# A change to a kernel

A Trainium2 kernel in raw Bass. Each change is traced through the code before it is run; then its result is given, and at the end why.

## The inputs

The reference program's inputs, by name, type and shape:

~~~text
x: float32 [64, 128, 128]
adj: int32 [64, 128, 128]
nodemask: float32 [64, 128]
L0_gnn_W_fwd: float32 [128, 128]
L0_gnn_W_bwd: float32 [128, 128]
L0_gnn_W_loop: float32 [128, 128]
L0_gnn_Wg_fwd: float32 [128, 128]
L0_gnn_Wg_bwd: float32 [128, 128]
L0_gnn_Wg_loop: float32 [128, 128]
L0_gnn_b_fwd: float32 [39, 128]
L0_gnn_b_bwd: float32 [39, 128]
L0_gnn_b_loop: float32 [1, 128]
L0_gnn_bg_fwd: float32 [39, 128]
L0_gnn_bg_bwd: float32 [39, 128]
L0_gnn_bg_loop: float32 [1, 128]
~~~

## The kernel

This version passes the check below.

~~~python
from contextlib import ExitStack
import numpy as np
import concourse.bass as bass
from concourse import mybir
F32 = mybir.dt.float32
F32R = mybir.dt.float32r
BF16 = mybir.dt.bfloat16
I32 = mybir.dt.int32
U32 = mybir.dt.uint32
ALU = mybir.AluOpType
ACT = mybir.ActivationFunctionType
AX = mybir.AxisListType
B = 64
N = 128
D = 128
R = 39
FIRST_REL = 2
EPS = 1e-5
HALF = 64
GB = 4
GROUPS = B // GB
RING = 4
ROUNDS = GROUPS // RING
WARM_UP = 12
WARM_STEP = 3
ACT_NORM = 3
STORE_LAG = 7
def gnn_resnorm_kernel(nc, x, adj, w_fwd, w_bwd, w_loop, wg_fwd, wg_bwd, wg_loop,
                       b_fwd, b_bwd, b_loop, bg_fwd, bg_bwd, bg_loop, out):
    x_g = x.rearrange("(g b) n d -> g n b d", b=GB)
    adj_g = adj.rearrange("(g b) n m -> g n b m", b=GB)
    out_g = out.rearrange("(g b) n d -> g n b d", b=GB)
    ctx = ExitStack()
    with ctx:
        def sb(name, shape, dt):
            return ctx.enter_context(nc.sbuf_tensor(name, shape, dt))
        def sem(name):
            return ctx.enter_context(nc.semaphore(name))
        def ring_sem(name):
            return [sem(f"{name}{k}") for k in range(RING)]
        ident = sb("ident", [128, 128], F32)
        shares = sb("shares", [128, 128], F32R)
        minus_half = sb("minus_half", [128, GB], F32)
        w_nat = sb("w_nat", [128, 3, D], F32)
        wg_nat = sb("wg_nat", [128, 3, D], F32)
        wgT = sb("wgT", [128, 3, D], F32)
        wcat_hi = sb("wcat_hi", [128, 2, D], F32R)
        wcat_lo = sb("wcat_lo", [128, 2, D], F32R)
        bias_f = sb("bias_f", [128, 2, D], F32)
        bias_rows = sb("bias_rows", [128, 1, 2 * D], F32R)
        warm = sb("warm", [128, 1], F32)
        x_sb = sb("x_sb", [128, RING, GB, D], F32)
        adj_sb = sb("adj_sb", [128, RING, GB, N], I32)
        mask = sb("mask", [128, RING, GB, N], F32)
        xT_hi = sb("xT_hi", [128, RING, GB * N], F32R)
        xT_lo = sb("xT_lo", [128, RING, GB * N], F32R)
        gate = sb("gate", [128, 2, GB, D], F32)
        vals = sb("vals", [128, RING, GB, D], F32)
        y = sb("y", [128, RING, GB, D], F32)
        o_sb = sb("o_sb", [128, RING, GB, D], F32)
        stats = sb("stats", [128, RING, GB, 3], F32)
        var_eps = sb("var_eps", [128, RING, GB], F32)
        neg_mean = sb("neg_mean", [128, RING, GB], F32)
        rstd = sb("rstd", [128, RING, GB], F32)
        shift = sb("shift", [128, RING, GB], F32)
        excess = sb("excess", [128, RING, GB, N], BF16)
        row_excess = sb("row_excess", [128, GROUPS], F32)
        row_max = sb("row_max", [128, 1], F32)
        all_max = sb("all_max", [1, 1], F32)
        general = sb("general", [1, 1], I32)
        wcat = sb("wcat", [128, 2, 3, D], F32)
        rel_b = sb("rel_b", [128, R, 2, D], F32)
        rel_bg = sb("rel_bg", [128, R, 2, D], F32)
        rel_id = sb("rel_id", [128, R], F32)
        gx = sb("gx", [128, D], F32)
        gadj = sb("gadj", [128, N], I32)
        gadj_pair = sb("gadj_pair", [128, 2, N], F32)
        gxT = sb("gxT", [128, N], F32)
        gh = sb("gh", [128, 2, 3, D], F32)
        gh_b = sb("gh_b", [128, 2, D], F32)
        gg_b = sb("gg_b", [128, 2, D], F32)
        ggate = sb("ggate", [128, 2, D], F32)
        gvals = sb("gvals", [128, 2, D], F32)
        gmask = sb("gmask", [128, 2, N], F32)
        gy = sb("gy", [128, D], F32)
        gbn = sb("gbn", [128, 6], F32)
        gmv = sb("gmv", [128, 2], F32)
        gve = sb("gve", [128, 1], F32)
        grstd = sb("grstd", [128, 1], F32)
        go = sb("go", [128, D], F32)
        xT_ps = [ctx.enter_context(nc.psum_tensor(f"xT_ps{i}", [128, 512], F32)) for i in range(2)]
        hg_ps = [ctx.enter_context(nc.psum_tensor(f"hg_ps{i}", [128, GB, 2, D], F32)) for i in range(2)]
        sum_ps = [ctx.enter_context(nc.psum_tensor(f"sum_ps{i}", [128, GB, D], F32)) for i in range(2)]
        weights_in = sem("weights_in")
        bias_in = sem("bias_in")
        ident_cleared = sem("ident_cleared")
        ident_ready = sem("ident_ready")
        const_ready = sem("const_ready")
        wT_done = sem("wT_done")
        wT_copied = sem("wT_copied")
        wprod_done = sem("wprod_done")
        wcat_step = sem("wcat_step")
        bias_step = sem("bias_step")
        x_in = ring_sem("x_in")
        adj_in = ring_sem("adj_in")
        mask_ready = ring_sem("mask_ready")
        adj_tested = ring_sem("adj_tested")
        xT_done = ring_sem("xT_done")
        hi_ready = ring_sem("hi_ready")
        lo_ready = ring_sem("lo_ready")
        hg_done = ring_sem("hg_done")
        gate_ready = ring_sem("gate_ready")
        vals_ready = ring_sem("vals_ready")
        sums_done = ring_sem("sums_done")
        y_ready = ring_sem("y_ready")
        stats_ready = ring_sem("stats_ready")
        rstd_step = sem("rstd_step")
        shift_ready = ring_sem("shift_ready")
        o_ready_act = ring_sem("o_ready_act")
        o_ready_dve = ring_sem("o_ready_dve")
        stored = ring_sem("stored")
        waits_apart = sem("waits_apart")
        row_max_ready = sem("row_max_ready")
        row_max_T = sem("row_max_T")
        all_max_ready = sem("all_max_ready")
        general_ready = sem("general_ready")
        g_weights_in = sem("g_weights_in")
        g_rel_in = sem("g_rel_in")
        g_rel_id = sem("g_rel_id")
        g_wT_done = sem("g_wT_done")
        g_wT_copied = sem("g_wT_copied")
        g_wprod_done = sem("g_wprod_done")
        g_wcat_ready = sem("g_wcat_ready")
        g_in = sem("g_in")
        g_adj_f = sem("g_adj_f")
        g_T_done = sem("g_T_done")
        g_T_ready = sem("g_T_ready")
        g_h_done = sem("g_h_done")
        g_h_copied = sem("g_h_copied")
        g_loop_biased = sem("g_loop_biased")
        g_loop_h_biased = sem("g_loop_h_biased")
        g_loop_gate = sem("g_loop_gate")
        g_loop_vals = sem("g_loop_vals")
        g_loop_sum = sem("g_loop_sum")
        g_biased = sem("g_biased")
        g_h_biased = sem("g_h_biased")
        g_gate = sem("g_gate")
        g_vals = sem("g_vals")
        g_rel_sum = sem("g_rel_sum")
        g_stat = sem("g_stat")
        g_rstd = sem("g_rstd")
        g_o = sem("g_o")
        g_stored = sem("g_stored")
        def run_slots(eng, slot, lag, peeled=1):
            for s in range(peeled * RING):
                slot(s // RING, s % RING)
            with eng.Fori(peeled, ROUNDS) as rnd:
                for k in range(RING):
                    slot(rnd, k)
            for s in range(lag):
                slot(ROUNDS + s // RING, s % RING)
        def at(rnd, k, back):
            q = (k - back) // RING
            if isinstance(rnd, int) and not 0 <= rnd + q < ROUNDS:
                return None
            return (k - back) % RING, (rnd + q if q else rnd)
        def wait(eng, sems, group, unit=1):
            if group is not None:
                k, rnd = group
                eng.wait_ge(sems[k], (rnd + 1) * unit)
        def wait_apart(eng, one, value):
            eng.wait_ge(one, value)
            eng.sem_inc(waits_apart, 1)
        def act_norm(rnd, k):
            return GB // 2 if isinstance(rnd, int) and rnd == ROUNDS and k == RING - 1 else ACT_NORM
        def wait_all_stored(eng):
            for k in range(RING):
                eng.wait_ge(stored[k], 16 * ROUNDS)
        block = ctx.enter_context(nc.Block())
        @block.sync
        def _(sp):
            sp.dma_start(w_nat[:, 0, :], w_loop).then_inc(weights_in, 16)
            sp.dma_start(wg_nat[:, 0, :], wg_loop).then_inc(weights_in, 16)
            def slot(rnd, k):
                here = at(rnd, k, 0)
                if here is not None:
                    group = rnd * RING + k
                    if at(rnd, k, RING) is not None:
                        wait_apart(sp, adj_tested[k], rnd)
                        wait_apart(sp, mask_ready[k], rnd)
                        sp.dma_start(adj_sb[:, k, :, :], adj_g[group]).then_inc(adj_in[k], 16)
                        wait_apart(sp, y_ready[k], rnd)
                    if not (isinstance(rnd, int) and group == 0):
                        sp.dma_start(x_sb[:, k, :, :], x_g[group]).then_inc(x_in[k], 16)
                    if at(rnd, k, RING) is None:
                        sp.dma_start(adj_sb[:, k, :, :], adj_g[group]).then_inc(adj_in[k], 16)
                back = at(rnd, k, STORE_LAG)
                if back is not None:
                    j = back[0]
                    wait_apart(sp, o_ready_act[j], back[1] + 1)
                    wait_apart(sp, o_ready_dve[j], back[1] + 1)
                    sp.dma_start(out_g[back[1] * RING + j], o_sb[:, j, :, :]).then_inc(stored[j], 16)
            run_slots(sp, slot, STORE_LAG, peeled=2)
            wait_all_stored(sp)
            sp.wait_ge(general_ready, 1)
            with sp.If(sp.value_load(general[0:1, 0:1]) != 0):
                for i, w in ((1, w_fwd), (2, w_bwd)):
                    sp.dma_start(w_nat[:, i, :], w).then_inc(g_weights_in, 16)
                for i, w in ((1, wg_fwd), (2, wg_bwd)):
                    sp.dma_start(wg_nat[:, i, :], w).then_inc(g_weights_in, 16)
                for i, (b, bg) in enumerate(((b_fwd, bg_fwd), (b_bwd, bg_bwd))):
                    sp.dma_start(rel_b[:, :, i, :], b.partition_broadcast(128)).then_inc(g_rel_in, 16)
                    sp.dma_start(rel_bg[:, :, i, :], bg.partition_broadcast(128)).then_inc(g_rel_in, 16)
                with sp.Fori(0, B) as b:
                    sp.dma_start(gx[:, :], x[b]).then_inc(g_in, 16)
                    sp.dma_start(gadj[:, :], adj[b]).then_inc(g_in, 16)
                    sp.wait_ge(g_o, b + 1)
                    sp.dma_start(out[b], go[:, :]).then_inc(g_stored, 16)
                    wait_apart(sp, g_stored, 16 * (b + 1))
        @block.gpsimd
        def _(pool):
            pool.memset(ident[:, :], 0.0).then_inc(ident_cleared, 1)
            pool.memset(shares[:, :].bitcast(F32), 1.0 / HALF).then_inc(const_ready, 1)
            pool.memset(minus_half[:, :], -0.5).then_inc(const_ready, 1)
            pool.wait_ge(ident_cleared, 1)
            pool.affine_select(out=ident[:, :], in_=ident[:, :], compare_op=ALU.not_equal, fill=1.0,
                               base=0, pattern=[[-1, 128]], channel_multiplier=1).then_inc(ident_ready, 1)
            pool.wait_ge(const_ready, 2)
            def rstd_of(rnd, k):
                wait_apart(pool, stats_ready[k], rnd + 1)
                pool.tensor_scalar(var_eps[:, k, :], stats[:, k, :, 2], 1.0 / D, EPS, ALU.mult, ALU.add)
                pool.tensor_scalar(neg_mean[:, k, :], stats[:, k, :, 1], -1.0, 0.0, ALU.mult, ALU.add)\
                    .then_inc(rstd_step, 1)
                step = 2 * (rnd * RING + k)
                pool.wait_ge(rstd_step, step + 1)
                pool.tensor_tensor(rstd[:, k, :], var_eps[:, k, :], minus_half[:, :], ALU.pow)\
                    .then_inc(rstd_step, 1)
                pool.wait_ge(rstd_step, step + 2)
                pool.tensor_tensor(shift[:, k, :], neg_mean[:, k, :], rstd[:, k, :], ALU.mult)\
                    .then_inc(shift_ready[k], 1)
            def slot(rnd, k):
                here = at(rnd, k, 0)
                if here is not None:
                    wait(pool, sums_done, at(rnd, k, RING))
                    wait_apart(pool, adj_in[k], 16 * (rnd + 1))
                    pool.tensor_scalar(mask[:, k, :, :], adj_sb[:, k, :, :], 1.0, 0.0, ALU.mult, ALU.add)\
                        .then_inc(mask_ready[k], 1)
                back = at(rnd, k, 3)
                if back is not None:
                    rstd_of(back[1], back[0])
            run_slots(pool, slot, 3)
            wait_all_stored(pool)
            pool.wait_ge(general_ready, 1)
            with pool.If(pool.value_load(general[0:1, 0:1]) != 0):
                pool.iota(rel_id[:, :], pattern=[[1, R]], base=FIRST_REL, channel_multiplier=0,
                          allow_small_or_imprecise_dtypes=True).then_inc(g_rel_id, 1)
                with pool.Fori(0, B) as b:
                    wait_apart(pool, g_in, 32 * (b + 1))
                    pool.tensor_copy(gadj_pair[:, 1, :], gadj[:, :]).then_inc(g_adj_f, 1)
                    wait_apart(pool, g_stat, 3 * b + 3)
                    pool.tensor_scalar(gve[:, :], gmv[:, 1:2], EPS, 1.0, ALU.add, ALU.mult).then_inc(g_rstd, 1)
                    pool.wait_ge(g_rstd, 2 * b + 1)
                    pool.tensor_tensor(grstd[:, :], gve[:, :], minus_half[:, 0:1], ALU.pow).then_inc(g_rstd, 1)
        @block.tensor
        def _(pe):
            def keep_busy(n):
                for _ in range(n):
                    pe.transpose(hg_ps[1][:, 0, 0, :], ident[:, :], ident[:, :])
            def transpose_x(group, k):
                wait(pe, x_in, group, 16)
                for b in range(GB):
                    t = pe.transpose(xT_ps[k % 2][:, b * N:(b + 1) * N], x_sb[:, k, b, :], ident[:, :])
                t.then_inc(xT_done[k], 1)
            pe.wait_ge(ident_ready, 1)
            keep_busy(WARM_UP)
            pe.wait_ge(weights_in, 32)
            pe.transpose(sum_ps[0][:, 0, :], w_nat[:, 0, :], ident[:, :])
            pe.transpose(sum_ps[0][:, 1, :], wg_nat[:, 0, :], ident[:, :]).then_inc(wT_done, 1)
            transpose_x((0, 0), 0)
            pe.wait_ge(wT_copied, 1)
            pe.matmul(sum_ps[1][:, 0, :], w_nat[:, 0, :], wgT[:, 0, :], start=True, stop=True)\
                .then_inc(wprod_done, 1)
            def start_with_bias(k):
                for b in range(0, GB, 2):
                    pe.matmul(hg_ps[k % 2][:, b:b + 2, :, :].rearrange("p b a d -> p b (a d)"), shares[:, :],
                              bias_rows[:, :, :].broadcast_to([128, 2, 2 * D]), start=True, stop=True)
            def project(k, graphs):
                for b in graphs:
                    for xT, w in ((xT_hi, wcat_hi), (xT_hi, wcat_lo), (xT_lo, wcat_hi)):
                        mm = pe.matmul(hg_ps[k % 2][:, b, :, :], xT[:, k, b * N:(b + 1) * N], w[:, :, :],
                                       start=False, stop=True, skip_group_check=True)
                return mm
            def aggregate(group, k):
                wait(pe, mask_ready, group)
                wait(pe, vals_ready, group)
                for b in range(GB):
                    mm = pe.matmul(sum_ps[k % 2][:, b, :], mask[:, k, b, :], vals[:, k, b, :],
                                   start=True, stop=True)
                mm.then_inc(sums_done[k], 1)
            def slot(rnd, k):
                here, projected, summed = at(rnd, k, 0), at(rnd, k, 1), at(rnd, k, 2)
                j = (k - 1) % RING
                early = isinstance(rnd, int) and rnd == 0 and k < 2
                def transpose_here():
                    if here is not None:
                        wait(pe, lo_ready, at(rnd, k, 2))
                        transpose_x(here, k)
                if early and k:
                    transpose_here()
                if projected is not None:
                    if early:
                        pe.wait_ge(bias_step, 2)
                        pe.wait_ge(wcat_step, 4)
                    wait(pe, vals_ready, at(rnd, k, 3))
                    start_with_bias(j)
                    wait(pe, lo_ready, projected)
                    project(j, range(0, 2))
                if not early:
                    transpose_here()
                if projected is not None:
                    project(j, range(2, 3))
                if summed is not None:
                    wait(pe, y_ready, at(rnd, k, 4))
                    aggregate(summed, summed[0])
                if projected is not None:
                    project(j, range(3, 4)).then_inc(hg_done[j], 1)
            run_slots(pe, slot, 2)
            pe.wait_ge(row_max_ready, 1)
            pe.transpose(xT_ps[0][0:1, 0:128], row_max[:, 0:1], ident[:, :]).then_inc(row_max_T, 1)
            wait_all_stored(pe)
            pe.wait_ge(general_ready, 1)
            with pe.If(pe.value_load(general[0:1, 0:1]) != 0):
                pe.wait_ge(g_weights_in, 64)
                for i in range(3):
                    pe.transpose(xT_ps[0][:, i * 128:(i + 1) * 128], w_nat[:, i, :], ident[:, :])
                for i in range(3):
                    t = pe.transpose(xT_ps[1][:, i * 128:(i + 1) * 128], wg_nat[:, i, :], ident[:, :])
                t.then_inc(g_wT_done, 1)
                pe.wait_ge(g_wT_copied, 1)
                for i in range(3):
                    mm = pe.matmul(sum_ps[0][:, i, :], w_nat[:, i, :], wgT[:, i, :], start=True, stop=True)
                mm.then_inc(g_wprod_done, 1)
                pe.wait_ge(g_wcat_ready, 2)
                with pe.Fori(0, B) as b:
                    pe.wait_ge(g_adj_f, b + 1)
                    pe.transpose(xT_ps[0][:, 0:128], gx[:, :], ident[:, :])
                    pe.transpose(xT_ps[0][:, 128:256], gadj_pair[:, 1, :], ident[:, :]).then_inc(g_T_done, 1)
                    pe.wait_ge(g_T_ready, b + 1)
                    for i in range(2):
                        mm = pe.matmul(hg_ps[i][:, 0:2, :, :].rearrange("p b a d -> p (b a d)")[:, 0:3 * D],
                                       gxT[:, :], wcat[:, i, :, :], start=True, stop=True)
                    mm.then_inc(g_h_done, 1)
                    pe.wait_ge(g_loop_vals, b + 1)
                    pe.matmul(sum_ps[0][:, 0, :], gmask[:, 0, :], gvals[:, 0, :], start=True, stop=False,
                              skip_group_check=True).then_inc(g_loop_sum, 1)
                    with pe.Fori(0, R) as r:
                        pe.wait_ge(g_vals, b * R + r + 1)
                        for i in range(2):
                            mm = pe.matmul(sum_ps[0][:, 0, :], gmask[:, i, :], gvals[:, i, :], start=False,
                                           stop=False, skip_group_check=True)
                        mm.then_inc(g_rel_sum, 1)
        @block.scalar
        def _(act):
            act.dma_start(x_sb[:, 0, :, :], x_g[0]).then_inc(x_in[0], 16)
            act.dma_start(bias_f[:, 0, :], b_loop.partition_broadcast(128)).then_inc(bias_in, 16)
            act.dma_start(bias_f[:, 1, :], bg_loop.partition_broadcast(128)).then_inc(bias_in, 16)
            act.wait_ge(ident_ready, 1)
            act.activation(warm[:, :], ident[:, 0:1], ACT.Sigmoid)
            def normalise(group, graphs):
                j = group[0]
                for b in graphs:
                    a = act.activation(o_sb[:, j, b, :], y[:, j, b, :], ACT.Identity,
                                       bias=shift[:, j, b:b + 1], scale=rstd[:, j, b:b + 1])
                return a
            def slot(rnd, k):
                here = at(rnd, k, 0)
                if here is not None:
                    wait(act, xT_done, here)
                    wait(act, hg_done, at(rnd, k, RING))
                    act.activation(xT_hi[:, k, :], xT_ps[k % 2][:, :], ACT.Copy).then_inc(hi_ready[k], 1)
                normalised = at(rnd, k, 4)
                if normalised is not None:
                    wait(act, shift_ready, normalised)
                    wait(act, stored, at(rnd, k, 4 + RING), 16)
                    normalise(normalised, range(act_norm(rnd, k) - 1))
                back = at(rnd, k, 1)
                if back is not None:
                    j = back[0]
                    wait(act, hg_done, back)
                    wait(act, vals_ready, at(rnd, k, 3))
                    act.activation(gate[:, j % 2, :, :], hg_ps[j % 2][:, :, 1, :], ACT.Sigmoid)\
                        .then_inc(gate_ready[j], 1)
                if normalised is not None:
                    last = act_norm(rnd, k) - 1
                    normalise(normalised, range(last, last + 1)).then_inc(o_ready_act[normalised[0]], 1)
                if here is not None:
                    wait(act, adj_in, here, 16)
                    group = rnd * RING + k
                    act.activation(excess[:, k, :, :], adj_sb[:, k, :, :].bitcast(U32), ACT.Relu, bias=-1.0,
                                   accum_out=row_excess[:, bass.ds(group, 1)]).then_inc(adj_tested[k], 1)
            run_slots(act, slot, 4, peeled=2)
            wait_all_stored(act)
            act.wait_ge(general_ready, 1)
            with act.If(act.value_load(general[0:1, 0:1]) != 0):
                with act.Fori(0, B) as b:
                    act.wait_ge(g_loop_biased, b + 1)
                    act.activation(ggate[:, 0, :], gg_b[:, 0, :], ACT.Sigmoid).then_inc(g_loop_gate, 1)
                    with act.Fori(0, R) as r:
                        act.wait_ge(g_biased, b * R + r + 1)
                        act.activation(ggate[:, :, :], gg_b[:, :, :], ACT.Sigmoid).then_inc(g_gate, 1)
        @block.vector
        def _(dve):
            dve.wait_ge(wT_done, 1)
            dve.tensor_copy(wgT[:, 0, :], sum_ps[0][:, 1, :]).then_inc(wT_copied, 1)
            def split_weights(part, ps, step):
                dve.tensor_copy(wcat_hi[:, part, :], ps).then_inc(wcat_step, 1)
                dve.wait_ge(wcat_step, step + 1)
                dve.tensor_tensor(wcat_lo[:, part, :], ps, wcat_hi[:, part, :].bitcast(F32), ALU.subtract)\
                    .then_inc(wcat_step, 1)
            split_weights(0, sum_ps[0][:, 0, :], 0)
            dve.wait_ge(bias_in, 32)
            dve.tensor_copy(bias_rows[:, 0, :], bias_f[:, :, :].rearrange("p a d -> p (a d)"))\
                .then_inc(bias_step, 1)
            dve.wait_ge(bias_step, 1)
            dve.tensor_tensor(bias_rows[HALF:128, 0, :], bias_f[HALF:128, :, :].rearrange("p a d -> p (a d)"),
                              bias_rows[HALF:128, 0, :].bitcast(F32), ALU.subtract).then_inc(bias_step, 1)
            dve.wait_ge(wprod_done, 1)
            split_weights(1, sum_ps[1][:, 0, :], 2)
            def slot(rnd, k):
                here = at(rnd, k, 0)
                if here is not None:
                    wait(dve, hg_done, at(rnd, k, RING))
                    wait(dve, hi_ready, here)
                    dve.tensor_tensor(xT_lo[:, k, :], xT_ps[k % 2][:, :], xT_hi[:, k, :].bitcast(F32), ALU.subtract)\
                        .then_inc(lo_ready[k], 1)
                summed = at(rnd, k, 2)
                if summed is not None:
                    j = summed[0]
                    wait(dve, sums_done, summed)
                    wait(dve, o_ready_act, at(rnd, k, 2 + RING))
                    wait(dve, o_ready_dve, at(rnd, k, 2 + RING))
                    dve.scalar_tensor_tensor(out=y[:, j, :, :], in0=sum_ps[j % 2][:, :, :], scalar=0.0,
                                             in1=x_sb[:, j, :, :], op0=ALU.max, op1=ALU.add)\
                        .then_inc(y_ready[j], 1)
                back = at(rnd, k, 1)
                if back is not None:
                    j = back[0]
                    wait(dve, gate_ready, back)
                    wait(dve, sums_done, at(rnd, k, 1 + RING))
                    dve.tensor_tensor(vals[:, j, :, :], hg_ps[j % 2][:, :, 0, :], gate[:, j % 2, :, :], ALU.mult)\
                        .then_inc(vals_ready[j], 1)
                if summed is not None:
                    j = summed[0]
                    wait(dve, y_ready, summed)
                    for b in range(0, GB, 2):
                        st = dve.bn_stats(stats[:, j, b:b + 2, :].rearrange("p b s -> p (b s)"),
                                          y[:, j, b:b + 2, :].rearrange("p b d -> p d b"))
                    st.then_inc(stats_ready[j], 1)
                back = at(rnd, k, 4)
                if back is not None:
                    j = back[0]
                    wait_apart(dve, shift_ready[j], back[1] + 1)
                    if at(rnd, k, 4 + RING) is not None:
                        wait_apart(dve, stored[j], 16 * back[1])
                    for b in range(act_norm(rnd, k), GB):
                        ts = dve.tensor_scalar(o_sb[:, j, b, :], y[:, j, b, :], rstd[:, j, b:b + 1],
                                               shift[:, j, b:b + 1], ALU.mult, ALU.add)
                    ts.then_inc(o_ready_dve[j], 1)
            run_slots(dve, slot, 4, peeled=2)
            wait(dve, adj_tested, (RING - 1, ROUNDS - 1))
            dve.tensor_reduce(row_max[:, :], row_excess[:, :], AX.X, ALU.max).then_inc(row_max_ready, 1)
            dve.wait_ge(row_max_T, 1)
            dve.tensor_reduce(all_max[:, :], xT_ps[0][0:1, 0:128], AX.X, ALU.max).then_inc(all_max_ready, 1)
            dve.wait_ge(all_max_ready, 1)
            dve.tensor_scalar(general[:, :], all_max[:, :], 0.0, None, ALU.is_gt).then_inc(general_ready, 1)
            wait_all_stored(dve)
            dve.wait_ge(general_ready, 1)
            with dve.If(dve.value_load(general[0:1, 0:1]) != 0):
                dve.wait_ge(g_wT_done, 1)
                dve.tensor_copy(wgT[:, :, :], xT_ps[1][:, 0:3 * D].rearrange("p (a d) -> p a d", a=3))\
                    .then_inc(g_wT_copied, 1)
                dve.tensor_copy(wcat[:, 0, :, :], xT_ps[0][:, 0:3 * D].rearrange("p (a d) -> p a d", a=3))\
                    .then_inc(g_wcat_ready, 1)
                dve.wait_ge(g_wprod_done, 1)
                dve.tensor_copy(wcat[:, 1, :, :], sum_ps[0][:, 0:3, :]).then_inc(g_wcat_ready, 1)
                dve.wait_ge(g_rel_in, 64)
                dve.wait_ge(g_rel_id, 1)
                with dve.Fori(0, B) as b:
                    dve.wait_ge(g_T_done, b + 1)
                    dve.tensor_copy(gxT[:, :], xT_ps[0][:, 0:128])
                    dve.tensor_copy(gadj_pair[:, 0, :], xT_ps[0][:, 128:256]).then_inc(g_T_ready, 1)
                    dve.wait_ge(g_h_done, b + 1)
                    for i in range(2):
                        cp = dve.tensor_copy(gh[:, i, :, :], hg_ps[i][:, 0:2, :, :]
                                             .rearrange("p b a d -> p (b a) d")[:, 0:3, :])
                    cp.then_inc(g_h_copied, 1)
                    dve.wait_ge(g_h_copied, b + 1)
                    dve.tensor_tensor(gg_b[:, 0, :], gh[:, 1, 0, :], bias_f[:, 1, :], ALU.add)\
                        .then_inc(g_loop_biased, 1)
                    dve.tensor_tensor(gh_b[:, 0, :], gh[:, 0, 0, :], bias_f[:, 0, :], ALU.add)\
                        .then_inc(g_loop_h_biased, 1)
                    dve.tensor_scalar(gmask[:, 0, :], gadj_pair[:, 1, :], 1.0, None, ALU.is_equal)
                    dve.wait_ge(g_loop_gate, b + 1)
                    dve.wait_ge(g_loop_h_biased, b + 1)
                    dve.tensor_tensor(gvals[:, 0, :], gh_b[:, 0, :], ggate[:, 0, :], ALU.mult)\
                        .then_inc(g_loop_vals, 1)
                    dve.wait_ge(g_T_ready, b + 1)
                    wait_apart(dve, g_loop_sum, b + 1)
                    with dve.Fori(0, R) as r:
                        dve.tensor_tensor(gg_b[:, :, :], gh[:, 1, 1:3, :], rel_bg[:, r, :, :], ALU.add)\
                            .then_inc(g_biased, 1)
                        dve.tensor_tensor(gh_b[:, :, :], gh[:, 0, 1:3, :], rel_b[:, r, :, :], ALU.add)\
                            .then_inc(g_h_biased, 1)
                        dve.tensor_scalar(gmask[:, :, :], gadj_pair[:, :, :], rel_id[:, bass.ds(r, 1)], None,
                                          ALU.is_equal)
                        dve.wait_ge(g_gate, b * R + r + 1)
                        dve.wait_ge(g_h_biased, b * R + r + 1)
                        dve.tensor_tensor(gvals[:, :, :], gh_b[:, :, :], ggate[:, :, :], ALU.mult)\
                            .then_inc(g_vals, 1)
                        dve.wait_ge(g_rel_sum, b * R + r + 1)
                    dve.scalar_tensor_tensor(out=gy[:, :], in0=sum_ps[0][:, 0, :], scalar=0.0, in1=gx[:, :],
                                             op0=ALU.max, op1=ALU.add).then_inc(g_stat, 1)
                    dve.wait_ge(g_stat, 3 * b + 1)
                    dve.bn_stats(gbn[:, :], gy[:, :]).then_inc(g_stat, 1)
                    wait_apart(dve, g_stat, 3 * b + 2)
                    dve.bn_aggr(gmv[:, :], gbn[:, :]).then_inc(g_stat, 1)
                    dve.wait_ge(g_rstd, 2 * b + 2)
                    dve.tensor_scalar(go[:, :], gy[:, :], gmv[:, 0:1], grstd[:, 0:1], ALU.subtract, ALU.mult)\
                        .then_inc(g_o, 1)
_INS = ["x", "adj"] + [f"L0_gnn_{p}_{d}" for p in ("W", "Wg", "b", "bg") for d in ("fwd", "bwd", "loop")]
def kernel(**inputs):
    import concourse.bacc as bacc
    from concourse.bass_utils import run_bass_kernel_spmd
    nc = bacc.Bacc("TRN2", target_bir_lowering=False, num_devices=1)
    arrays, args = {}, []
    for name in _INS:
        a = np.ascontiguousarray(inputs[name])
        arrays[f"in_{name}"] = a
        args.append(nc.dram_tensor(f"in_{name}", a.shape, mybir.dt.from_np(a.dtype), kind="ExternalInput").ap())
    out = nc.dram_tensor("out", (B, N, D), F32, kind="ExternalOutput").ap()
    gnn_resnorm_kernel(nc, *args, out)
    result = run_bass_kernel_spmd(nc, [arrays], core_ids=[0])
    return result.results[0]["out"]
~~~

## The check

Each version is built for the chip and then run in the instruction-level simulator with its race detector on. The run must end, and the outputs must be finite and agree with the reference within bounds. A version can fail by a data race, a semaphore race, a deadlock, NaN or inf, wrong values, a read of memory that it has not written, or a refusal by the build. The simulator fills memory that was never written with NaN and refuses most reads of bytes that still belong to an earlier tile. The race detector takes semaphore waits and drains, with what follows from them, as order. Queue order serves between TensorE's matmuls and transposes, except in the row-tile case below; on another engine it does not order a compute instruction's write after an earlier compute instruction's read, whatever the distance. It also counts as data races, when nothing orders them, two engines on one PSUM bank and 32-partition quadrant, reads included; two matmuls from different row tiles of one tiling mode into one bank and quadrant; and two Pool instructions in which different Q7 cores both read or both write the same 16 partitions, the cores being counted from each operand's start partition. A wait on an engine's compute instruction covers its earlier compute instructions. Most reads of SBUF or PSUM bytes last written under another tensor's name are refused, padding included.

## Change 1, to the kernel above

~~~diff
--- before.py
+++ after.py
@@ -24,6 +24,7 @@
 WARM_UP = 12
 WARM_STEP = 3
 ACT_NORM = 3
+ACT_NORM_LAST = 2
 STORE_LAG = 7
 def gnn_resnorm_kernel(nc, x, adj, w_fwd, w_bwd, w_loop, wg_fwd, wg_bwd, wg_loop,
                        b_fwd, b_bwd, b_loop, bg_fwd, bg_bwd, bg_loop, out):
@@ -119,6 +120,10 @@
         o_ready_act = ring_sem("o_ready_act")
         o_ready_dve = ring_sem("o_ready_dve")
         stored = ring_sem("stored")
+        half_projected = sem("half_projected")
+        half_gated = sem("half_gated")
+        half_valued = sem("half_valued")
+        half_summed = sem("half_summed")
         waits_apart = sem("waits_apart")
         row_max_ready = sem("row_max_ready")
         row_max_T = sem("row_max_T")
@@ -171,8 +176,24 @@
         def wait_apart(eng, one, value):
             eng.wait_ge(one, value)
             eng.sem_inc(waits_apart, 1)
-        def act_norm(rnd, k):
-            return GB // 2 if isinstance(rnd, int) and rnd == ROUNDS and k == RING - 1 else ACT_NORM
+        def parts(group):
+            last = isinstance(group[1], int) and group == (RING - 1, ROUNDS - 1)
+            return (range(0, GB // 2), range(GB // 2, GB)) if last else (range(GB),)
+        def span(graphs):
+            return slice(graphs[0], graphs[-1] + 1)
+        def wait_part(eng, sems, half, group, graphs):
+            if graphs[-1] < GB - 1:
+                eng.wait_ge(half, 1)
+            else:
+                wait(eng, sems, group)
+        def part_sem(sems, half, group, graphs):
+            return half if graphs[-1] < GB - 1 else sems[group[0]]
+        def sums_of(group, graphs):
+            if 0 < graphs[0] and len(parts(group)) > 1:
+                return xT_ps[0][:, graphs[0] * D:(graphs[-1] + 1) * D].rearrange("p (b d) -> p b d", d=D)
+            return sum_ps[group[0] % 2][:, span(graphs), :]
+        def act_norm(group):
+            return ACT_NORM_LAST if len(parts(group)) > 1 else ACT_NORM
         def wait_all_stored(eng):
             for k in range(RING):
                 eng.wait_ge(stored[k], 16 * ROUNDS)
@@ -284,23 +305,33 @@
                 for b in range(0, GB, 2):
                     pe.matmul(hg_ps[k % 2][:, b:b + 2, :, :].rearrange("p b a d -> p b (a d)"), shares[:, :],
                               bias_rows[:, :, :].broadcast_to([128, 2, 2 * D]), start=True, stop=True)
+            def project_hi(k, graphs):
+                for b in graphs:
+                    for w in (wcat_hi, wcat_lo):
+                        pe.matmul(hg_ps[k % 2][:, b, :, :], xT_hi[:, k, b * N:(b + 1) * N], w[:, :, :],
+                                  start=False, stop=True, skip_group_check=True)
+            def project_lo(k, graphs):
+                for b in graphs:
+                    mm = pe.matmul(hg_ps[k % 2][:, b, :, :], xT_lo[:, k, b * N:(b + 1) * N], wcat_hi[:, :, :],
+                                   start=False, stop=True, skip_group_check=True)
+                return mm
             def project(k, graphs):
-                for b in graphs:
-                    for xT, w in ((xT_hi, wcat_hi), (xT_hi, wcat_lo), (xT_lo, wcat_hi)):
-                        mm = pe.matmul(hg_ps[k % 2][:, b, :, :], xT[:, k, b * N:(b + 1) * N], w[:, :, :],
-                                       start=False, stop=True, skip_group_check=True)
-                return mm
-            def aggregate(group, k):
+                project_hi(k, graphs)
+                return project_lo(k, graphs)
+            def aggregate(group):
+                k = group[0]
                 wait(pe, mask_ready, group)
-                wait(pe, vals_ready, group)
-                for b in range(GB):
-                    mm = pe.matmul(sum_ps[k % 2][:, b, :], mask[:, k, b, :], vals[:, k, b, :],
-                                   start=True, stop=True)
-                mm.then_inc(sums_done[k], 1)
+                for graphs in parts(group):
+                    wait_part(pe, vals_ready, half_valued, group, graphs)
+                    for b in graphs:
+                        mm = pe.matmul(sums_of(group, graphs)[:, b - graphs[0], :], mask[:, k, b, :],
+                                       vals[:, k, b, :], start=True, stop=True)
+                    mm.then_inc(part_sem(sums_done, half_summed, group, graphs), 1)
             def slot(rnd, k):
                 here, projected, summed = at(rnd, k, 0), at(rnd, k, 1), at(rnd, k, 2)
                 j = (k - 1) % RING
                 early = isinstance(rnd, int) and rnd == 0 and k < 2
+                last = projected is not None and len(parts(projected)) > 1
                 def transpose_here():
                     if here is not None:
                         wait(pe, lo_ready, at(rnd, k, 2))
@@ -310,19 +341,25 @@
                 if projected is not None:
                     if early:
                         pe.wait_ge(bias_step, 2)
-                        pe.wait_ge(wcat_step, 4)
                     wait(pe, vals_ready, at(rnd, k, 3))
                     start_with_bias(j)
+                    if early:
+                        pe.wait_ge(wcat_step, 4)
+                    wait(pe, hi_ready, projected)
+                    project_hi(j, range(0, 2))
                     wait(pe, lo_ready, projected)
-                    project(j, range(0, 2))
+                    mm = project_lo(j, range(0, 2))
+                    if last:
+                        mm.then_inc(half_projected, 1)
+                        project(j, range(2, 4)).then_inc(hg_done[j], 1)
                 if not early:
                     transpose_here()
-                if projected is not None:
+                if projected is not None and not last:
                     project(j, range(2, 3))
                 if summed is not None:
                     wait(pe, y_ready, at(rnd, k, 4))
-                    aggregate(summed, summed[0])
-                if projected is not None:
+                    aggregate(summed)
+                if projected is not None and not last:
                     project(j, range(3, 4)).then_inc(hg_done[j], 1)
             run_slots(pe, slot, 2)
             pe.wait_ge(row_max_ready, 1)
@@ -366,39 +403,47 @@
             act.dma_start(bias_f[:, 1, :], bg_loop.partition_broadcast(128)).then_inc(bias_in, 16)
             act.wait_ge(ident_ready, 1)
             act.activation(warm[:, :], ident[:, 0:1], ACT.Sigmoid)
+            def copy_hi(group):
+                k, rnd = group
+                wait(act, xT_done, group)
+                wait(act, hg_done, at(rnd, k, RING))
+                act.activation(xT_hi[:, k, :], xT_ps[k % 2][:, :], ACT.Copy).then_inc(hi_ready[k], 1)
+            def make_gate(group):
+                k, rnd = group
+                wait(act, vals_ready, at(rnd, k, 2))
+                for graphs in parts(group):
+                    wait_part(act, hg_done, half_projected, group, graphs)
+                    act.activation(gate[:, k % 2, span(graphs), :], hg_ps[k % 2][:, span(graphs), 1, :],
+                                   ACT.Sigmoid).then_inc(part_sem(gate_ready, half_gated, group, graphs), 1)
             def normalise(group, graphs):
-                j = group[0]
+                k, rnd = group
+                if graphs[0] == 0:
+                    wait(act, shift_ready, group)
+                    wait(act, stored, at(rnd, k, RING), 16)
                 for b in graphs:
-                    a = act.activation(o_sb[:, j, b, :], y[:, j, b, :], ACT.Identity,
-                                       bias=shift[:, j, b:b + 1], scale=rstd[:, j, b:b + 1])
-                return a
+                    a = act.activation(o_sb[:, k, b, :], y[:, k, b, :], ACT.Identity,
+                                       bias=shift[:, k, b:b + 1], scale=rstd[:, k, b:b + 1])
+                if graphs[-1] == act_norm(group) - 1:
+                    a.then_inc(o_ready_act[k], 1)
+            def test(group):
+                k, rnd = group
+                wait(act, adj_in, group, 16)
+                act.activation(excess[:, k, :, :], adj_sb[:, k, :, :].bitcast(U32), ACT.Relu, bias=-1.0,
+                               accum_out=row_excess[:, bass.ds(rnd * RING + k, 1)]).then_inc(adj_tested[k], 1)
             def slot(rnd, k):
-                here = at(rnd, k, 0)
-                if here is not None:
-                    wait(act, xT_done, here)
-                    wait(act, hg_done, at(rnd, k, RING))
-                    act.activation(xT_hi[:, k, :], xT_ps[k % 2][:, :], ACT.Copy).then_inc(hi_ready[k], 1)
-                normalised = at(rnd, k, 4)
+                here, gated, normalised = at(rnd, k, 0), at(rnd, k, 1), at(rnd, k, 4)
+                copy_hi(here)
                 if normalised is not None:
-                    wait(act, shift_ready, normalised)
-                    wait(act, stored, at(rnd, k, 4 + RING), 16)
-                    normalise(normalised, range(act_norm(rnd, k) - 1))
-                back = at(rnd, k, 1)
-                if back is not None:
-                    j = back[0]
-                    wait(act, hg_done, back)
-                    wait(act, vals_ready, at(rnd, k, 3))
-                    act.activation(gate[:, j % 2, :, :], hg_ps[j % 2][:, :, 1, :], ACT.Sigmoid)\
-                        .then_inc(gate_ready[j], 1)
+                    normalise(normalised, range(0, ACT_NORM - 1))
+                if gated is not None:
+                    make_gate(gated)
                 if normalised is not None:
-                    last = act_norm(rnd, k) - 1
-                    normalise(normalised, range(last, last + 1)).then_inc(o_ready_act[normalised[0]], 1)
-                if here is not None:
-                    wait(act, adj_in, here, 16)
-                    group = rnd * RING + k
-                    act.activation(excess[:, k, :, :], adj_sb[:, k, :, :].bitcast(U32), ACT.Relu, bias=-1.0,
-                                   accum_out=row_excess[:, bass.ds(group, 1)]).then_inc(adj_tested[k], 1)
-            run_slots(act, slot, 4, peeled=2)
+                    normalise(normalised, range(ACT_NORM - 1, ACT_NORM))
+                test(here)
+            run_slots(act, slot, 0, peeled=2)
+            make_gate((RING - 1, ROUNDS - 1))
+            for k in range(RING):
+                normalise((k, ROUNDS - 1), range(0, act_norm((k, ROUNDS - 1))))
             wait_all_stored(act)
             act.wait_ge(general_ready, 1)
             with act.If(act.value_load(general[0:1, 0:1]) != 0):
@@ -426,47 +471,66 @@
                               bias_rows[HALF:128, 0, :].bitcast(F32), ALU.subtract).then_inc(bias_step, 1)
             dve.wait_ge(wprod_done, 1)
             split_weights(1, sum_ps[1][:, 0, :], 2)
+            def copy_lo(group):
+                k, rnd = group
+                wait(dve, hg_done, at(rnd, k, RING))
+                wait(dve, hi_ready, group)
+                dve.tensor_tensor(xT_lo[:, k, :], xT_ps[k % 2][:, :], xT_hi[:, k, :].bitcast(F32), ALU.subtract)\
+                    .then_inc(lo_ready[k], 1)
+            def make_vals(group):
+                k, rnd = group
+                wait(dve, sums_done, at(rnd, k, RING))
+                for graphs in parts(group):
+                    wait_part(dve, gate_ready, half_gated, group, graphs)
+                    dve.tensor_tensor(vals[:, k, span(graphs), :], hg_ps[k % 2][:, span(graphs), 0, :],
+                                      gate[:, k % 2, span(graphs), :], ALU.mult)\
+                        .then_inc(part_sem(vals_ready, half_valued, group, graphs), 1)
+            def make_y(group, graphs):
+                k, rnd = group
+                wait(dve, o_ready_act, at(rnd, k, RING))
+                wait(dve, o_ready_dve, at(rnd, k, RING))
+                wait_part(dve, sums_done, half_summed, group, graphs)
+                stt = dve.scalar_tensor_tensor(out=y[:, k, span(graphs), :], in0=sums_of(group, graphs),
+                                               scalar=0.0, in1=x_sb[:, k, span(graphs), :], op0=ALU.max, op1=ALU.add)
+                if graphs[-1] == GB - 1:
+                    stt.then_inc(y_ready[k], 1)
+            def measure(group):
+                k = group[0]
+                wait(dve, y_ready, group)
+                for b in range(0, GB, 2):
+                    st = dve.bn_stats(stats[:, k, b:b + 2, :].rearrange("p b s -> p (b s)"),
+                                      y[:, k, b:b + 2, :].rearrange("p b d -> p d b"))
+                st.then_inc(stats_ready[k], 1)
+            def normalise(group):
+                k, rnd = group
+                wait_apart(dve, shift_ready[k], rnd + 1)
+                if at(rnd, k, RING) is not None:
+                    wait_apart(dve, stored[k], 16 * rnd)
+                for b in range(act_norm(group), GB):
+                    ts = dve.tensor_scalar(o_sb[:, k, b, :], y[:, k, b, :], rstd[:, k, b:b + 1],
+                                           shift[:, k, b:b + 1], ALU.mult, ALU.add)
+                ts.then_inc(o_ready_dve[k], 1)
             def slot(rnd, k):
-                here = at(rnd, k, 0)
-                if here is not None:
-                    wait(dve, hg_done, at(rnd, k, RING))
-                    wait(dve, hi_ready, here)
-                    dve.tensor_tensor(xT_lo[:, k, :], xT_ps[k % 2][:, :], xT_hi[:, k, :].bitcast(F32), ALU.subtract)\
-                        .then_inc(lo_ready[k], 1)
-                summed = at(rnd, k, 2)
+                gated, summed, normalised = at(rnd, k, 1), at(rnd, k, 2), at(rnd, k, 4)
+                copy_lo(at(rnd, k, 0))
                 if summed is not None:
-                    j = summed[0]
-                    wait(dve, sums_done, summed)
-                    wait(dve, o_ready_act, at(rnd, k, 2 + RING))
-                    wait(dve, o_ready_dve, at(rnd, k, 2 + RING))
-                    dve.scalar_tensor_tensor(out=y[:, j, :, :], in0=sum_ps[j % 2][:, :, :], scalar=0.0,
-                                             in1=x_sb[:, j, :, :], op0=ALU.max, op1=ALU.add)\
-                        .then_inc(y_ready[j], 1)
-                back = at(rnd, k, 1)
-                if back is not None:
-                    j = back[0]
-                    wait(dve, gate_ready, back)
-                    wait(dve, sums_done, at(rnd, k, 1 + RING))
-                    dve.tensor_tensor(vals[:, j, :, :], hg_ps[j % 2][:, :, 0, :], gate[:, j % 2, :, :], ALU.mult)\
-                        .then_inc(vals_ready[j], 1)
+                    make_y(summed, range(GB))
+                if gated is not None:
+                    make_vals(gated)
                 if summed is not None:
-                    j = summed[0]
-                    wait(dve, y_ready, summed)
-                    for b in range(0, GB, 2):
-                        st = dve.bn_stats(stats[:, j, b:b + 2, :].rearrange("p b s -> p (b s)"),
-                                          y[:, j, b:b + 2, :].rearrange("p b d -> p d b"))
-                    st.then_inc(stats_ready[j], 1)
-                back = at(rnd, k, 4)
-                if back is not None:
-                    j = back[0]
-                    wait_apart(dve, shift_ready[j], back[1] + 1)
-                    if at(rnd, k, 4 + RING) is not None:
-                        wait_apart(dve, stored[j], 16 * back[1])
-                    for b in range(act_norm(rnd, k), GB):
-                        ts = dve.tensor_scalar(o_sb[:, j, b, :], y[:, j, b, :], rstd[:, j, b:b + 1],
-                                               shift[:, j, b:b + 1], ALU.mult, ALU.add)
-                    ts.then_inc(o_ready_dve[j], 1)
-            run_slots(dve, slot, 4, peeled=2)
+                    measure(summed)
+                if normalised is not None:
+                    normalise(normalised)
+            run_slots(dve, slot, 0, peeled=2)
+            before, last = (RING - 2, ROUNDS - 1), (RING - 1, ROUNDS - 1)
+            make_vals(last)
+            make_y(before, range(GB))
+            make_y(last, parts(last)[0])
+            measure(before)
+            make_y(last, parts(last)[1])
+            measure(last)
+            for k in range(RING):
+                normalise((k, ROUNDS - 1))
             wait(dve, adj_tested, (RING - 1, ROUNDS - 1))
             dve.tensor_reduce(row_max[:, :], row_excess[:, :], AX.X, ALU.max).then_inc(row_max_ready, 1)
             dve.wait_ge(row_max_T, 1)
~~~

### Trace

1. The hunks in order.
- Constant `ACT_NORM_LAST = 2`.
- Four semaphores: `half_projected`, `half_gated`, `half_valued`, `half_summed`.
- Helpers `parts`, `span`, `wait_part`, `part_sem`, `sums_of` and `act_norm(group)`. Group (3,3), number 15, splits into graphs 0-1 and 2-3. The second half's sums go to `xT_ps[0][:, 256:512]`.
- PE: `project` splits into `project_hi` and `project_lo`; `aggregate` runs per part.
- PE slot: the `wcat_step` wait moves after `start_with_bias`, a `hi_ready` wait is new, and the `last` branch increments `half_projected`.
- ACT: helpers, lag 0, explicit tail with a split `make_gate` reading `hg_ps[1]`.
- DVE: helpers, lag 0, explicit tail with split `make_vals` and `make_y` on `hg_ps[1]`, `sum_ps[1]`, `xT_ps[0]`.

2. When does `parts` split? It needs an int round and `group == (3, 3)`. Inside `Fori` the round is a register, `isinstance` is false and the comparison is skipped. PE's tail slot (4,0) has `at(4,0,1)`: q = -1, giving (3,3), so `last` is true. PE's slot (4,1) has `at(4,1,2)` = (3,3), so `aggregate` splits. ACT and DVE pass (3,3) directly. All three engines agree on the split.

3. With lag 0, is `here` ever None in `copy_hi(here)`, `test(here)` or `copy_lo`? Peeled slots have rounds 0 and 1, loop rounds are registers, and no tail slot runs. It is never None.

4. Do the re-based waits name the same groups? `make_gate` at slot (1,0): gated = (3,0), `at(0,3,2)` = (1,0); the old `at(1,0,3)` = (1,0). `make_y` at slot (2,1): summed = (3,1), `at(1,3,4)` = (3,0); the old `at(2,1,6)`: q = -2, (3,0). In ACT's `normalise` at slot (2,2): group (2,1), `stored[2] >= 16`, as before. DVE's `stored[k] >= 16 * rnd` also matches. `normalise` increments `o_ready_act` once per group: on `range(2,3)` in the slots, and on `range(0,3)` or `range(0,2)` in the tail. DVE covers graphs 3 or 2-3. Each `o_ready` semaphore reaches 4.

5. Early PE slot (0,1). `start_with_bias` reads `shares` and `bias_rows` only, so `bias_step >= 2` suffices for `bias_rows`. `wcat_step >= 4` stands before `project_hi`, the first reader of `wcat_hi` and `wcat_lo`. `xT_hi` is covered by `wait(pe, hi_ready, projected)`, and `xT_lo` by the `lo_ready` wait before `project_lo`. `hi_ready[k]` rises once per round. Each graph still gets three `start=False` matmuls on top of the bias, in another order, and nothing clears the bank in between.

6. Banks of `hg_ps`. The shape `[128, 4, 2, 128]` fp32 is 4096 bytes per partition, 1024 bytes per graph. `xT_ps` takes 2 banks, `hg_ps` 4, `sum_ps` 2: all 8, so each tensor sits on bank boundaries. Graphs 0-1 fill the first bank of `hg_ps[1]` (call it bank P) and graphs 2-3 the second (bank Q). The Trainium skill, "PSUM — Partial Sum Buffer", states that two engines on one bank and quadrant at once collide, reads against reads included, and at different addresses too.

7. Group 15 through `hg_ps[1]`, all 128 partitions.
- PE writes P, increments `half_projected`, then writes Q and brings `hg_done[3]` to 4.
- ACT part 1 waits `half_projected >= 1` and reads `hg_ps[1][:, 0:2, 1, :]`, bank P, while PE is on Q. Different banks.
- ACT part 2 waits `hg_done[3] >= 4` and reads `[:, 2:4, 1, :]`, bank Q.
- DVE part 1 waits `half_gated >= 1` and reads `[:, 0:2, 0, :]`, bank P. ACT's P read is complete by that increment, and ACT part 2 and PE are on Q.
- DVE part 2 waits `gate_ready[3] >= 4`, raised by ACT part 2, which followed `hg_done`. Bank Q is then free of both.
No pair meets on one bank. The earlier users of `hg_ps[1]` and `gate[:, 1]` belong to group 13, covered by `vals_ready[1] >= 4` on PE (`at(4,0,3)`) and on ACT (`at(3,3,2)`).

8. The sums of group 15. PE slot (4,1) waits `y_ready` at `at(4,1,4)` = (1,3), so DVE has finished reading `sum_ps[1]` for group 13. Part 1 waits `half_valued` and writes `sum_ps[1][:, 0:2, :]`. Part 2 waits `vals_ready[3] >= 4` and writes `xT_ps[0]` columns 256-511. DVE's `make_y(last, 0-1)` reads `sum_ps[1]` after `half_summed`, while PE is on `xT_ps[0]`. Are the earlier readers of `xT_ps[0]` done? They are ACT's `copy_hi` and DVE's `copy_lo` of group 14. `copy_lo` waited `hi_ready[2]`, and PE waited `lo_ready[2] >= 4` in slot (3,3) as `projected`. Both reads are ordered before the write. `make_y(last, 2-3)` reads after `sums_done[3] >= 4`, under the name that was written.

9. The later transpose into `xT_ps[0][0:1, 0:128]` shares that bank with DVE's read in step 8. PE waits `row_max_ready`, raised by DVE's `tensor_reduce`, which is issued after `make_y(last, 2-3)`. A wait on an engine's compute instruction covers its earlier compute instructions, so the read precedes the transpose.

10. DVE neighbours in the tail. The first half of `y[:, 3]` has no increment. `measure(last)` waits `y_ready[3] >= 4` on the second half, which covers the first. The previous readers of `y[:, 3]` are the normalises of group 11, covered by the `o_ready_act[3]` and `o_ready_dve[3]` waits at 3, and `bn_stats` of group 11, which precedes that DVE normalise. `vals[:, 3]` is guarded by `sums_done[3] >= 3`. `stats[:, 3]` was last read by Pool for group 11, and DVE waited `shift_ready[3] >= 3` in slot (3,3). For `stats[:, 2]`, slot (3,2) waited the same way. Pool's writes of `rstd[:, k]` follow `stats_ready[k]`, which follows `make_y`'s `o_ready` waits.

11. Does the tail order lock? The loop ends with ACT having gated up to 14 and normalised up to 11. DVE has vals up to 14, y and stats up to 13, and normalised up to 11.
- PE (4,0): `vals_ready[1]` (13) and `lo_ready[3]` (15) come from the loop. All of group 15 is projected before `aggregate(14)`, which needs `y_ready[0]` (12) and `vals_ready[2]` (14), both done.
- ACT `make_gate(15)` is its first tail work and, beyond `vals_ready[1]` (13) from the loop, needs only PE's projection.
- DVE `make_vals(15)`, beyond `sums_done[3] >= 3` (11) from the loop, needs only ACT's gates. `make_y(14)` needs `sums_done[2] >= 4` and the `o_ready` of group 10.
- PE (4,1) then gets `half_valued` and `vals_ready[3]`, and DVE's two halves follow.
- Pool's `rstd_of` for 12 to 15 needs stats, all produced before DVE's first tail normalise. It waits on no normalise.
- `stored[k] >= 48` is the store of groups 8-11, issued by SP at slots 15-18 after `o_ready` of those groups, which come from the loop.
- SP's loads wait `y_ready` up to group 11, also from the loop.
No cycle forms. Each `half_` semaphore gets one increment and one wait value, so no wait is ambiguous.

12. Legality. The new matmul outputs are 128 fp32 columns inside one bank. Each new DVE instruction has one PSUM input. The `sums_of` view is rearranged and then indexed to `[128, 128]`, a contiguous range. No memory is added.

13. Weighing. No unordered access, ambiguous wait or cycle was found. The riskiest new access is PE's write of the second-half sums into `xT_ps[0]`, closed behind by the `lo_ready` wait of slot (3,3) and ahead by `pe.wait_ge(row_max_ready, 1)`. The split of `hg_ps[1]` rests on the bank boundary of step 6. The version is expected to pass.

Verdict before the run: it passes the check (chance of passing: 85 in 100).

### Result

The version passed the check.

## Why change 1 passed

A near version failed with a data race:

~~~text
PsumBankConflict: PSUM bank conflict (core 0): DVE READ(sum_ps1) and the earlier PE WRITE(sum_ps1) both use PSUM bank 7, partitions 0-31, and nothing orders them: the earlier instruction is PE instruction #367 and engine DVE is only synchronized with PE instructions through #365.
Prior Instruction I-739 :  PE Matmult out=[dt.float32@sum_ps1_set+384:[[512, 128], [1, 128]]] in=[dt.float32@vals_set+1920:[[2048, 128], [1, 128]], dt.float32@mask_set+1920:[[2048, 128], [1, 128]]] start_tensor_calc=True stop_tensor_calc=True tile_size=(128, 128) tile_position=(0, 0)  update:S[sums_done3]++1
[cut]
~~~

From that version to this one:

~~~diff
--- before.py
+++ after.py
@@ -189,4 +189,8 @@
         def part_sem(sems, half, group, graphs):
             return half if graphs[-1] < GB - 1 else sems[group[0]]
+        def sums_of(group, graphs):
+            if 0 < graphs[0] and len(parts(group)) > 1:
+                return xT_ps[0][:, graphs[0] * D:(graphs[-1] + 1) * D].rearrange("p (b d) -> p b d", d=D)
+            return sum_ps[group[0] % 2][:, span(graphs), :]
         def act_norm(group):
             return ACT_NORM_LAST if len(parts(group)) > 1 else ACT_NORM
@@ -321,6 +325,6 @@
                     wait_part(pe, vals_ready, half_valued, group, graphs)
                     for b in graphs:
-                        mm = pe.matmul(sum_ps[k % 2][:, b, :], mask[:, k, b, :], vals[:, k, b, :],
-                                       start=True, stop=True)
+                        mm = pe.matmul(sums_of(group, graphs)[:, b - graphs[0], :], mask[:, k, b, :],
+                                       vals[:, k, b, :], start=True, stop=True)
                     mm.then_inc(part_sem(sums_done, half_summed, group, graphs), 1)
             def slot(rnd, k):
@@ -487,5 +491,5 @@
                 wait(dve, o_ready_dve, at(rnd, k, RING))
                 wait_part(dve, sums_done, half_summed, group, graphs)
-                stt = dve.scalar_tensor_tensor(out=y[:, k, span(graphs), :], in0=sum_ps[k % 2][:, span(graphs), :],
+                stt = dve.scalar_tensor_tensor(out=y[:, k, span(graphs), :], in0=sums_of(group, graphs),
                                                scalar=0.0, in1=x_sb[:, k, span(graphs), :], op0=ALU.max, op1=ALU.add)
                 if graphs[-1] == GB - 1:
~~~

The weak place is the split sum of group 15, ring slot 3. `sum_ps[1]` is `[128, 4, 128]` fp32, 2048 bytes per partition, so all four graphs share one bank. `make_y(last, parts(last)[0])` reads graphs 0-1 after `half_summed` alone, which orders DVE behind PE's first two matmuls and not behind the next two.

The near version sent those two to `sum_ps[k % 2][:, b, :]`. Its message names DVE's read of `sum_ps1` and PE's write at `+384` (graph 3, 3 × 128), the matmul that raises `sums_done3`. DVE is synchronized through #365, two before #367, and the code issues graph 1's matmul, which raises `half_summed`, two matmuls before graph 3's. The columns differ. The Trainium skill, "PSUM — Partial Sum Buffer", states that two engines on one bank and quadrant collide even at different addresses, and the message agrees. The original kernel was safe because DVE waited on `sums_done`, raised by the group's last matmul.

Here `sums_of` returns `xT_ps[0]` columns 256-511 for graphs 2-3, a separate bank. Its last readers, `copy_hi` and `copy_lo` of group 14, lie behind PE's wait `lo_ready[2] >= 4`. DVE reads it after `sums_done[3] >= 4`, and the later transpose into it stands behind `pe.wait_ge(row_max_ready, 1)`. The split of `hg_ps[1]` needs no such move: at 1024 bytes per graph, each half fills its own bank. A run on the chip: not run.

The trace in hindsight. Step 8 decided it: DVE reads `sum_ps[1]` after `half_summed` while PE writes `xT_ps[0]`, whose earlier readers lie behind `lo_ready[2] >= 4`. Step 9 closed the later transpose, and steps 6 and 7 the split of `hg_ps[1]`. Two phrases are loose. In step 5, "in another order" holds only for how the matmuls of different graphs interleave: each graph's three matmuls keep their order. In step 12, the 128 columns hold for the matmuls of `aggregate`: those of `project_hi` and `project_lo` write 256 columns, as before, inside one bank. Step 6 inferred the bank alignment from the total of 8 banks without a printed address; the message's bank 7 for `sum_ps1` fits it, and the pass raised no conflict on `hg_ps[1]`. Step 8 did not state that `sum_ps[1]` is a single bank, the reason `sums_of` exists; the near version's run shows it.

To carry over. When a PSUM result is split so that a reader starts on the first part while TensorE writes the rest, compute the bytes per partition of each part and check that the parts lie in different banks. For a borrowed bank, find the waits that order its previous readers and its next writer.
